# A change to a kernel

A Trainium2 kernel in Tile for eight cores. Each change is traced through the code before it is run; then its result is given, and at the end why.

## The reference

~~~python
import numpy as np
import jax
import jax.numpy as jnp
def _softmax(x, axis=-1):
    return jax.nn.softmax(x, axis=axis)
def _gelu(x):
    return jax.nn.gelu(x, approximate=True)
def _silu(x):
    return jax.nn.silu(x)
def _sigmoid(x):
    return jax.nn.sigmoid(x)
def _layernorm(x, axis=-1, eps=1e-05):
    m = jnp.mean(x, axis=axis, keepdims=True)
    v = jnp.var(x, axis=axis, keepdims=True)
    return (x - m) / jnp.sqrt(v + eps)
def _scatter_add(tgt, idx, src, axis=0):
    return tgt.at[idx].add(src)
def _segment_sum(src, seg, n):
    return jax.ops.segment_sum(src, seg, n)
kernel_name = 'mk_prb_d1_jaxref_r4_0970cb'
def setup_float32(seed: int=0):
    np.random.seed(seed)
    _w = jnp.asarray
    def _L0_attn_setup():
        import jax, jax.numpy as jnp
        import numpy as np
        B, L, D = (2, 512, 256)
        H, HD = (16, 64)
        LD = 64
        key = jax.random.key(0)
        ks = jax.random.split(key, 6)
        s = lambda fan_in: 1.0 / np.sqrt(fan_in)
        x_bld = jax.random.normal(ks[0], (B, L, D), dtype=jnp.float32)
        Wq = jax.random.normal(ks[1], (D, H, HD), dtype=jnp.float32) * s(D)
        Wkv_down = jax.random.normal(ks[2], (D, LD), dtype=jnp.float32) * s(D)
        Wk_up = jax.random.normal(ks[3], (LD, H, HD), dtype=jnp.float32) * s(LD)
        Wv_up = jax.random.normal(ks[4], (LD, H, HD), dtype=jnp.float32) * s(LD)
        Wout = jax.random.normal(ks[5], (H, HD, D), dtype=jnp.float32) * s(H * HD)
        return {'x_bld': x_bld, 'Wq': Wq, 'Wkv_down': Wkv_down, 'Wk_up': Wk_up, 'Wv_up': Wv_up, 'Wout': Wout}
    _L0_attn_in = _L0_attn_setup()
    def _L0_ffn_setup():
        import jax, jax.numpy as jnp
        import numpy as np
        D_MODEL = 256
        key = jax.random.key(0)
        k_x, k_w, k_a1, k_a2 = jax.random.split(key, 4)
        x = jax.random.normal(k_x, (4, 512, D_MODEL), dtype=jnp.float32)
        weight = jax.random.normal(k_w, (D_MODEL, D_MODEL), dtype=jnp.float32) * 0.02
        aux_weight1 = jax.random.normal(k_a1, (D_MODEL, D_MODEL), dtype=jnp.float32) * 0.02
        aux_weight2 = jax.random.normal(k_a2, (D_MODEL, D_MODEL), dtype=jnp.float32) * 0.02
        bias = jnp.zeros((D_MODEL,), dtype=jnp.float32)
        return {'x': x, 'weight': weight, 'aux_weight1': aux_weight1, 'aux_weight2': aux_weight2, 'bias': bias}
    _L0_ffn_in = _L0_ffn_setup()
    _d = {'L0_attn_x_bld': _L0_attn_in['x_bld'], 'L0_attn_Wq': _L0_attn_in['Wq'], 'L0_attn_Wkv_down': _L0_attn_in['Wkv_down'], 'L0_attn_Wk_up': _L0_attn_in['Wk_up'], 'L0_attn_Wv_up': _L0_attn_in['Wv_up'], 'L0_attn_Wout': _L0_attn_in['Wout'], 'L0_ffn_weight': _L0_ffn_in['weight'], 'L0_ffn_aux_weight1': _L0_ffn_in['aux_weight1'], 'L0_ffn_aux_weight2': _L0_ffn_in['aux_weight2'], 'L0_ffn_bias': _L0_ffn_in['bias']}
    _x0 = _d['L0_attn_x_bld']
    _d['L0_attn_x_bld'] = jax.random.normal(jax.random.fold_in(jax.random.key(0), 1), (8, 1024, 256), dtype=_x0.dtype)
    del _x0
    return _d
def reference_float32(L0_attn_x_bld, L0_attn_Wq, L0_attn_Wkv_down, L0_attn_Wk_up, L0_attn_Wv_up, L0_attn_Wout, L0_ffn_weight, L0_ffn_aux_weight1, L0_ffn_aux_weight2, L0_ffn_bias):
    def _L0_attn_ref(x_bld, Wq, Wkv_down, Wk_up, Wv_up, Wout):
        import jax, jax.numpy as jnp
        import numpy as np
        B, L, D = (2, 512, 256)
        H, HD = (16, 64)
        LD = 64
        q_blhd = jnp.einsum('bld,dhk->blhk', x_bld, Wq)
        latent_bll = jnp.einsum('bld,dc->blc', x_bld, Wkv_down)
        k_blhd = jnp.einsum('blc,chk->blhk', latent_bll, Wk_up)
        v_blhd = jnp.einsum('blc,chk->blhk', latent_bll, Wv_up)
        attn = jnp.einsum('bqhd,bkhd->bhqk', q_blhd, k_blhd) / jnp.sqrt(jnp.asarray(HD, dtype=x_bld.dtype))
        l = x_bld.shape[1]
        mask = (jnp.arange(l)[None, :] <= jnp.arange(l)[:, None])[None, None]
        neg_inf = jnp.finfo(attn.dtype).min
        attn = jax.nn.softmax(jnp.where(mask, attn, neg_inf), axis=-1)
        y_blhd = jnp.einsum('bhqk,bkhd->bqhd', attn, v_blhd)
        return jnp.einsum('bqhd,hdo->bqo', y_blhd, Wout)
    def _L0_ffn_ref(x, weight, aux_weight1, aux_weight2, bias):
        import jax, jax.numpy as jnp
        import numpy as np
        D_MODEL = 256
        h = jnp.einsum('btc,cd->btd', x, weight)
        h = jnp.einsum('btc,cd->btd', h, aux_weight1)
        h = jnp.einsum('btc,cd->btd', h, aux_weight2)
        return jnp.tanh(h + bias)
    x = L0_attn_x_bld
    xn = _layernorm(x, axis=-1)
    x = x + _L0_attn_ref(xn, L0_attn_Wq, L0_attn_Wkv_down, L0_attn_Wk_up, L0_attn_Wv_up, L0_attn_Wout) + _L0_ffn_ref(xn, L0_ffn_weight, L0_ffn_aux_weight1, L0_ffn_aux_weight2, L0_ffn_bias)
    return x
_drawn_inputs = setup_float32
def setup_float32(seed=0):
    import zlib
    import numpy as np
    out = dict(_drawn_inputs(seed))
    spreads = {'L0_ffn_bias': (0.0, 0.1)}
    factors = {}
    for name, (base, spread) in spreads.items():
        noise = np.random.default_rng([zlib.crc32(name.encode()), seed]).standard_normal(out[name].shape)
        drawn = base * np.exp(spread * noise) if base else spread * noise
        out[name] = jnp.asarray(drawn.astype(out[name].dtype))
    for name, factor in factors.items():
        out[name] = (out[name] * factor).astype(out[name].dtype)
    return out
def setup_inputs():
    return {k: jnp.asarray(v).astype(jnp.bfloat16) for k, v in setup_float32(0).items()}
def reference(**inputs):
    out = reference_float32(**{k: v.astype(jnp.float32) for k, v in inputs.items()})
    return jax.tree.map(lambda v: v.astype(jnp.bfloat16), out)
~~~

## The kernel

This version passes the check below.

~~~python
from contextlib import ExitStack
import concourse.tile as tile
from concourse import bass, mybir
from concourse.libnrt import PhysicalAddress
from concourse.replica_groups import get_dma_mask_from_physical, logical_to_physical_core_id
BF = mybir.dt.bfloat16
F32 = mybir.dt.float32
ACT = mybir.ActivationFunctionType
ALU = mybir.AluOpType
ET = mybir.EngineType
NC = 4
ORDER = (3, 2, 1, 0)
LAST = ORDER[-1]
WIDE = (3, 2)
def input_shard_spec():
    return {"L0_attn_x_bld": (("core_a", "core_b", "hbm"), None, None)}
def kernel(tc, ins, outs):
    nc = tc.nc
    x = ins["L0_attn_x_bld"]
    out = outs[0]
    with (
        tc.sbuf_pool(name="const", bufs=1) as cp,
        tc.sbuf_pool(name="work", bufs=2) as wp,
        tc.sbuf_pool(name="pp", bufs=12) as pp,
        tc.psum_pool(name="ps", bufs=1) as sps,
        tc.psum_pool(name="po", bufs=1) as ops,
        tc.psum_pool(name="pm", bufs=1) as mps,
    ):
        msgs = [[2 * c, 2 * c + 1] for c in ORDER[:-1]] + [[2 * LAST], [2 * LAST + 1]]
        recv = [cp.tile([128, 8, len(m), 256], BF, name=f"recv{i}") for i, m in enumerate(msgs)]
        with tc.collective(replica_groups=[list(range(8))], shared_outs=[r[:] for r in recv], sems=NC + 1) as cc:
            with tc.manual_schedule(engines={ET.PE, ET.Activation, ET.DVE, ET.Pool}):
                body(tc, nc, cc, ins, x, out, recv, cp, wp, pp, sps, ops, mps)
def body(tc, nc, cc, ins, x, out, recv, cp, wp, pp, sps, ops, mps):
    warm = cp.tile([128, 512], BF, name="warm")
    nc.vector.memset(warm[:], 0.0)
    x_sb = cp.tile([128, 8, 256], BF, name="x_sb")
    xr = x[0].rearrange("(t p) d -> p t d", p=128)
    kw_sb = cp.tile([64, 1024], BF, name="kw_sb")
    wv_sb = cp.tile([64, 1024], BF, name="wv_sb")
    wq_sb = cp.tile([128, 2, 1024], BF, name="wq_sb")
    wqr = ins["L0_attn_Wq"].rearrange("(c p) h k -> p c (h k)", p=128)
    wd_sb = cp.tile([128, 2, 2, 64], BF, name="wd_sb")
    wdr = ins["L0_attn_Wkv_down"].rearrange("(c p) l -> p c l", p=128)
    wo_sb = cp.tile([128, 8, 256], BF, name="wo_sb")
    w1_sb = cp.tile([128, 2, 256], BF, name="w1_sb")
    w2_sb = cp.tile([128, 2, 256], BF, name="w2_sb")
    w3_sb = cp.tile([128, 2, 256], BF, name="w3_sb")
    bias_sb = cp.tile([128, 256], BF, name="bias_sb")
    ident = cp.tile([128, 128], BF, name="ident")
    def ld_x(i, eng):
        eng.dma_start(out=x_sb[:, 2 * i:2 * i + 2, :], in_=xr[:, 2 * i:2 * i + 2, :])
    ld_x(3, nc.sync)
    nc.scalar.dma_start(out=kw_sb[:], in_=ins["L0_attn_Wk_up"].rearrange("c h k -> c (h k)"))
    ld_x(0, nc.sync)
    nc.scalar.dma_start(out=wq_sb[:, :, 0:512], in_=wqr[:, :, 0:512])
    ld_x(1, nc.sync)
    nc.scalar.dma_start(out=wd_sb[:, :, 0, :], in_=wdr)
    ld_x(2, nc.sync)
    nc.sync.dma_start(out=wq_sb[:, :, 512:1024], in_=wqr[:, :, 512:1024])
    nc.sync.dma_start(out=wv_sb[:], in_=ins["L0_attn_Wv_up"].rearrange("c h k -> c (h k)"))
    nc.sync.dma_start(out=wo_sb[:], in_=ins["L0_attn_Wout"].rearrange("(j s) k o -> (s k) j o", s=2))
    nc.sync.dma_start(out=w1_sb[:], in_=ins["L0_ffn_weight"].rearrange("(c p) o -> p c o", p=128))
    nc.sync.dma_start(out=w2_sb[:], in_=ins["L0_ffn_aux_weight1"].rearrange("(c p) o -> p c o", p=128))
    nc.sync.dma_start(out=w3_sb[:], in_=ins["L0_ffn_aux_weight2"].rearrange("(c p) o -> p c o", p=128))
    nc.sync.dma_start(out=bias_sb[:], in_=ins["L0_ffn_bias"][None, :].to_broadcast([128, 256]))
    nhalf = cp.tile([128, 2], F32, name="nhalf")
    nc.gpsimd.memset(nhalf[:], -0.5)
    nc.gpsimd.memset(ident[:], 1.0)
    nc.gpsimd.affine_select(out=ident[:], in_=ident[:], pattern=[[-1, 128]], compare_op=ALU.is_equal,
                            fill=0.0, base=0, channel_multiplier=1)
    wkbd = cp.tile([128, 8, 128], BF, name="wkbd")
    wvbd = cp.tile([128, 8, 128], BF, name="wvbd")
    nc.vector.memset(wkbd[:], 0.0)
    nc.vector.memset(wvbd[:], 0.0)
    lat_aug = cp.tile([128, 8, 65], BF, name="lat_aug")
    nc.vector.memset(lat_aug[:, :, 64:65], 1.0)
    flip = [0]
    def stage(shape, dt):
        flip[0] += 1
        n = ("m", "s0", "o", "s1", "s2")[flip[0] % 5]
        return {"m": mps, "o": ops, "s2": s2ps}.get(n, sps).tile(shape, dt, name=n)
    bank = ["m"]
    def misc(shape, dt):
        return {"m": mps, "o": ops}.get(bank[0], late_pool[0]).tile(shape, dt, name=bank[0])
    late_pool = [None]
    wide = ExitStack()
    s2ps = wide.enter_context(tc.psum_pool(name="ps2", bufs=1))
    narrow = ExitStack()
    def split_slot():
        wide.close()
        late_pool[0] = narrow.enter_context(tc.psum_pool(name="pl", bufs=1))
    st = cp.tile([128, 8, 6], F32, name="st")
    mv = cp.tile([128, 8, 2], F32, name="mv")
    rstd = cp.tile([128, 8, 1], F32, name="rstd")
    xn = cp.tile([128, 8, 256], BF, name="xn")
    xnT = cp.tile([128, 2, 1024], BF, name="xnT")
    def ln_stats(i):
        for t in (2 * i, 2 * i + 1):
            nc.vector.bn_stats(out=st[:, t, :], in_=x_sb[:, t, :])
            nc.vector.bn_aggr(out=mv[:, t, :], in_=st[:, t, :])
        t2 = slice(2 * i, 2 * i + 2)
        nc.gpsimd.tensor_scalar_add(rstd[:, t2, :], mv[:, t2, 1:2], 1e-5)
        nc.gpsimd.tensor_tensor(out=rstd[:, t2, :], in0=rstd[:, t2, :], in1=nhalf[:, :, None], op=ALU.pow)
    def ln_norm(i, eng):
        for t in (2 * i, 2 * i + 1):
            eng.tensor_scalar(out=xn[:, t, :], in0=x_sb[:, t, :], scalar1=mv[:, t, 0:1],
                              scalar2=rstd[:, t, :], op0=ALU.subtract, op1=ALU.mult)
    def evac(eng, out_, in_):
        if eng == "A":
            nc.scalar.copy(out=out_, in_=in_)
        else:
            nc.vector.tensor_copy(out=out_, in_=in_)
    def xn_t(i, alloc, eng):
        pt = alloc([128, 2, 2, 128], BF)
        for c in range(2):
            for k in range(2):
                nc.tensor.transpose(pt[:, c, k, :], xn[:, 2 * i + k, c * 128:(c + 1) * 128], ident[:])
        evac(eng, xnT[:, :, i * 256:(i + 1) * 256], pt[:].rearrange("p c k q -> p c (k q)"))
    wqT = cp.tile([128, 8, 2, 128], BF, name="wqT")
    wqk = cp.tile([128, 2, 8, 128], BF, name="wqk")
    wvo = cp.tile([128, 8, 256], BF, name="wvo")
    w12T = cp.tile([128, 2, 256], BF, name="w12T")
    w1T = cp.tile([128, 2, 256], BF, name="w1T")
    wf = cp.tile([128, 2, 256], BF, name="wf")
    xf = cp.tile([128, 8, 256], F32, name="xf")
    def kv_t(dst, src, alloc, engs):
        pt = alloc([128, 8, 64], BF)
        for j in range(8):
            nc.tensor.transpose(pt[:, j, :], src[:, j * 128:(j + 1) * 128], ident[0:64, 0:64])
        for a in range(2):
            for s in range(2):
                h = slice(s * 64, s * 64 + 64)
                evac(engs[a], dst[h, 4 * a:4 * a + 4, h], pt[h, 4 * a:4 * a + 4, :])
    def wq_t(jj, alloc, eng):
        pt = alloc([128, 2, 2, 128], BF)
        for k in range(2):
            for c in range(2):
                nc.tensor.transpose(pt[:, k, c, :], wq_sb[:, c, (2 * jj + k) * 128:(2 * jj + k + 1) * 128], ident[:])
        evac(eng, wqT[:, 2 * jj:2 * jj + 2].rearrange("p a b c -> p (a b c)"), pt[:].rearrange("p a b c -> p (a b c)"))
    def wqk_mm(half, c, alloc, eng):
        pw = alloc([128, 4, 128], F32)
        for i in range(4):
            j = 4 * half + i
            nc.tensor.matmul(pw[:, i, :], lhsT=wqT[:, j, c, :], rhs=wkbd[:, j, :], start=True, stop=True)
        evac(eng, wqk[:, c, 4 * half:4 * half + 4, :], pw[:])
    latT = cp.tile([128, 1024], BF, name="latT")
    def lat(i, alloc, engs):
        pl = alloc([128, 384], F32)
        q = slice(i * 256, i * 256 + 256)
        for c in range(2):
            nc.tensor.matmul(pl[:, 0:256], lhsT=wd_sb[:, c, :, :].rearrange("p a l -> p (a l)"),
                             rhs=xnT[:, c, q], start=(c == 0), stop=(c == 1))
        for k in range(2):
            t = 2 * i + k
            for c in range(2):
                nc.tensor.matmul(pl[:, 256 + 64 * k:320 + 64 * k], lhsT=xnT[:, c, t * 128:(t + 1) * 128],
                                 rhs=wd_sb[:, c, 0, :], start=(c == 0), stop=(c == 1))
        evac(engs[0], latT[:, q], pl[:, 0:256])
        evac(engs[1], lat_aug[:, 2 * i:2 * i + 2, 0:64], pl[:, 256:384].rearrange("p (a b) -> p a b", a=2))
    def wvo_mm(i, eng="D"):
        pw = misc([128, 2, 256], F32)
        for k in range(2):
            nc.tensor.matmul(pw[:, k, :], lhsT=wvbd[:, 2 * i + k, :], rhs=wo_sb[:, 2 * i + k, :], start=True, stop=True)
        evac(eng, wvo[:, 2 * i:2 * i + 2], pw[:])
    def w1_t():
        pt = misc([128, 2, 2, 128], BF)
        for c in range(2):
            for k in range(2):
                nc.tensor.transpose(pt[:, k, c, :], w1_sb[:, c, k * 128:(k + 1) * 128], ident[:])
        nc.vector.tensor_copy(out=w1T[:].rearrange("p a b -> p (a b)"), in_=pt[:].rearrange("p a b c -> p (a b c)"))
    def wf_mm(dst, lh, rh):
        pw = misc([128, 2, 256], F32)
        for m in range(2):
            for c in range(2):
                nc.tensor.matmul(pw[:, m, :], lhsT=lh[:, c, m * 128:(m + 1) * 128], rhs=rh[:, c, :],
                                 start=(c == 0), stop=(c == 1))
        nc.vector.tensor_copy(out=dst[:], in_=pw[:])
    hbs = {}
    def ffn_a(i):
        pf = misc([128, 2, 256], F32)
        for k in range(2):
            for c in range(2):
                t = 2 * i + k
                nc.tensor.matmul(pf[:, k, :], lhsT=xnT[:, c, t * 128:(t + 1) * 128], rhs=wf[:, c, :],
                                 start=(c == 0), stop=(c == 1))
        hbs[i] = cp.tile([128, 2, 256], F32, name=f"hb{i}")
        nc.vector.tensor_add(hbs[i][:], pf[:], bias_sb[:, None, :].to_broadcast([128, 2, 256]))
    def ffn_b(i):
        nc.scalar.activation(out=hbs[i][:], in_=hbs[i][:], func=ACT.Tanh)
        nc.gpsimd.tensor_add(xf[:, 2 * i:2 * i + 2, :], hbs[i][:], x_sb[:, 2 * i:2 * i + 2, :])
    qT = cp.tile([128, NC, 8, 256], BF, name="qT")
    def qproj(c, j, eng="D", alloc=misc):
        pq = alloc([128, 2, 256], F32)
        for i in range(2):
            for k in range(2):
                nc.tensor.matmul(pq[:, i, :], lhsT=wqk[:, k, j + i, :], rhs=xnT[:, k, c * 256:(c + 1) * 256],
                                 start=(k == 0), stop=(k == 1))
        evac(eng, qT[:, c, j:j + 2, :], pq[:])
    rall = cp.tile([128, NC, 8, 2, 2], F32, name="rall")
    outt = cp.tile([128, NC, 2, 256], BF, name="outt")
    ons = {c: cp.tile([128, 2, 8, 128], BF, name=f"on{c}") for c in range(NC)}
    oTs = {c: cp.tile([128, 8, 256], BF, name=f"oT{c}") for c in range(NC)}
    def y_half(c, qb):
        py = misc([128, 256], F32)
        for j in range(8):
            nc.tensor.matmul(py[:], lhsT=oTs[c][:, j, qb * 128:(qb + 1) * 128], rhs=wvo[:, j, :],
                             start=(j == 0), stop=(j == 7))
        nc.vector.tensor_add(outt[:, c, qb], py[:], xf[:, 2 * c + qb, :])
    def send(ci, c, tt):
        lo, hi = tt[0] - 2 * c, tt[-1] - 2 * c + 1
        for arm in tc.SwitchCoreId([ET.Pool, ET.SP], n=128):
            me = arm.logical % 8
            base = arm.logical - me
            dst = logical_to_physical_core_id(base, arm.node_id_4)
            dpa = PhysicalAddress.from_phys(dst, node_id=arm.node_id_4)
            if me == 0:
                orr = out.rearrange("b (t p) d -> p b t d", p=128)
                nc.sync.dma_start(out=orr[:, 0, tt[0]:tt[-1] + 1, :], in_=outt[:, c, lo:hi])
            else:
                mask = get_dma_mask_from_physical(arm.pa.phys, dst)
                cc.remote_dma(recv[ci][:, me], outt[:, c, lo:hi], remote_sem=cc.sems[ci],
                              pid=dpa.pnc, routing_id=dpa.rid, dma_engine_mask=mask)
    def receive(ci, tt, engs):
        for arm in tc.SwitchCoreId([ET.Pool, ET.SP, ET.Activation], n=128):
            me = arm.logical % 8
            base = arm.logical - me
            dst = logical_to_physical_core_id(base, arm.node_id_4)
            if me == 0:
                cc.wait_entry_barrier(synchronizes=[recv[ci][:]])
                inc = 0
                for r in range(1, 8):
                    p = logical_to_physical_core_id(base + r, arm.node_id_4)
                    inc += bin(get_dma_mask_from_physical(p, dst)).count("1")
                cc.wait_inc(cc.sems[ci], inc, acquire=[recv[ci][:]])
                orr = out.rearrange("b (t p) d -> p b t d", p=128)
                for i, t in enumerate(tt):
                    engs[i].dma_start(out=orr[:, 1:8, t, :], in_=recv[ci][:, 1:8, i, :])
    def s_part(c, j, g, n):
        sp = (s2ps if n == 2 else sps).tile([128, 2, 512], F32, name=f"s{n}")
        pt = pp.tile([128, 2, 512], BF, name="pt")
        if g < c:
            blocks = [(2 * g, 0, 0), (2 * g + 1, 256, 0)]
            w = 512
        else:
            blocks = [(2 * c, 0, 0), (2 * c + 1, 256, 128)]
            w = 384
        for kb, col, q0 in blocks:
            for s in range(2):
                h = slice(s * 64, s * 64 + 64)
                nc.tensor.matmul(sp[:, s, col:col + 256 - q0], lhsT=latT[h, kb * 128:(kb + 1) * 128],
                                 rhs=qT[h, c, j, q0:256], start=True, stop=True)
        nc.scalar.activation(out=pt[:, :, 0:w], in_=sp[:, :, 0:w], func=ACT.Exp, scale=0.125)
        if g == c:
            v = pt[:].rearrange("p s (b q) -> p s b q", b=2)[:, :, :, 0:128]
            nc.gpsimd.affine_select(out=v, in_=v, pattern=[[0, 2], [0, 2], [1, 128]], compare_op=ALU.is_ge,
                                    fill=0.0, base=0, channel_multiplier=-1)
        return pt, blocks
    pos = {}
    seen = {}
    def pv_part(c, j, pt, blocks):
        first = (c, j) not in pos
        if first:
            pos[c, j] = misc([128, 2, 2, 65], F32)
            seen[c, j] = 0
        po = pos[c, j]
        for kb, col, q0 in blocks:
            for qb in range(q0 // 128, 2):
                for s in range(2):
                    o = col + qb * 128 - q0
                    nc.tensor.matmul(po[:, qb, s, :], lhsT=pt[:, s, o:o + 128], rhs=lat_aug[:, kb, :],
                                     start=first, stop=True, skip_group_check=True)
                    first = False
        seen[c, j] += 1
        if seen[c, j] == c + 1:
            nc.vector.reciprocal(out=rall[:, c, j], in_=po[:, :, :, 64])
            nc.vector.tensor_mul(ons[c][:, :, j, :].rearrange("p b (s k) -> p b s k", s=2), po[:, :, :, 0:64],
                                 rall[:, c, j][:, :, :, None].to_broadcast([128, 2, 2, 64]))
            return True
        return False
    def tr(c, j, n=2):
        pt = misc([128, n, 256], BF)
        for i in range(n):
            for qb in range(2):
                nc.tensor.transpose(pt[:, i, qb * 128:(qb + 1) * 128], ons[c][:, qb, j + i, :], ident[:])
        nc.vector.tensor_copy(out=oTs[c][:, j:j + n, :], in_=pt[:, :, :])
    ws = s2ps.tile([128, 2, 512], F32, name="s2")
    for _ in range(6):
        nc.tensor.matmul(ws[:, 0, :], lhsT=warm[:, 0:128], rhs=warm[:], start=True, stop=True)
    def dummy(n):
        pd = mps.tile([128, 256], F32, name="m")
        for _ in range(n):
            nc.tensor.matmul(pd[:], lhsT=warm[:, 0:128], rhs=warm[:, 0:256], start=True, stop=True)
    ln_stats(3)
    kv_t(wkbd, kw_sb, stage, "AA")
    wq_t(0, stage, "A")
    wq_t(1, stage, "A")
    ln_stats(0)
    nc.gpsimd.tensor_copy(out=wd_sb[:, :, 1, :], in_=wd_sb[:, :, 0, :])
    ln_norm(3, nc.vector)
    xn_t(3, stage, "A")
    ln_stats(1)
    wqk_mm(0, 0, stage, "A")
    wqk_mm(0, 1, stage, "A")
    ln_norm(0, nc.vector)
    xn_t(0, stage, "A")
    ln_stats(2)
    lat(3, stage, "DD")
    qproj(3, 0, "A", stage)
    ln_norm(1, nc.vector)
    lat(0, stage, "DD")
    xn_t(1, stage, "A")
    ln_norm(2, nc.vector)
    ylast = []
    def y_last(j):
        if not ylast:
            ylast.append(late_pool[0].tile([128, 2, 256], F32, name="p"))
        for qb in range(2):
            nc.tensor.matmul(ylast[0][:, qb, :], lhsT=oTs[LAST][:, j, qb * 128:(qb + 1) * 128], rhs=wvo[:, j, :],
                             start=(j == 0 and qb == 0), stop=(j == 7), skip_group_check=True)
    G = []
    for c in ORDER:
        for j in range(8):
            G += [(c, j, g) for g in [c] + list(range(c))]
    B = [G[i:i + 2] for i in range(0, len(G), 2)]
    nb = len(B)
    start = {c: min(b for b in range(nb) if any(g[0] == c for g in B[b])) for c in ORDER}
    X2PE, PE2X, SW, COL = 0.16, 0.20, 0.217, 0.000513
    T = {"pe": 9.2, "A": 9.2, "D": 9.8, "Pool": 9.2}
    rdy = {("q", ORDER[0], 0): 9.2, ("q", ORDER[0], 1): 9.2, ("lat", 3): 9.2, ("lat", 0): 9.8, "xn1": 9.8, "xn3": 9.0,
           "xn0": 9.0, "wq0": 9.0, "wo": 10.0, "w1": 10.5}
    free = {"o": 9.2, "m": 9.2, 0: 9.2, 1: 9.2, 2: 9.2}
    fillers = []
    phase = [0]
    def F(name, cols, f, deps, evs, outs):
        fillers.append(dict(name=name, cost=cols * COL, f=f, deps=deps, evs=evs, outs=outs, ph=phase[0]))
    def L(f, *a):
        return lambda: f(*a)
    def q_fill(c, j):
        F(f"q{c}{j}", 1024, L(qproj, c, j), [f"xn{c}", "wqk%d" % (j // 4)] if j >= 4 else [f"xn{c}"], [("D", 0.6)],
          [("q", c, j), ("q", c, j + 1)])
    def lat_fill(i):
        F(f"lat{i}", 768, L(lat, i, misc, "DD"), [f"xn{i}"], [("D", 0.331), ("D", 0.2)], [("lat", i)])
    c1, c2, c3 = (start[c] for c in ORDER[1:])
    lat_fill(1)
    F("xn2", 512, L(xn_t, 2, misc, "D"), [], [("D", 0.331)], ["xn2"])
    lat_fill(2)
    F("wqt2", 512, L(wq_t, 2, misc, "D"), [], [("D", 0.331)], ["wqt2"])
    q_fill(ORDER[0], 2)
    F("wqt3", 512, L(wq_t, 3, misc, "D"), [], [("D", 0.331)], ["wqt3"])
    F("wqk10", 512, L(wqk_mm, 1, 0, misc, "D"), ["wqt2", "wqt3"], [("D", 0.598)], ["wqk10"])
    F("wqk11", 512, L(wqk_mm, 1, 1, misc, "D"), ["wqt2", "wqt3"], [("D", 0.598)], ["wqk1"])
    q_fill(ORDER[0], 4)
    q_fill(ORDER[0], 6)
    F("kvt", 1000, L(kv_t, wvbd, wv_sb, misc, "DD"), ["wo"], [("D", 0.8)], ["wvbd"])
    F("w1t", 512, L(w1_t), ["w1"], [("D", 0.331)], ["w1T"])
    F("wvo0", 512, L(wvo_mm, 0), ["wvbd"], [("D", 0.598)], ["wvo0"])
    F("w12", 1024, L(wf_mm, w12T, w2_sb, w1T), ["w1T"], [("D", 0.598)], ["w12"])
    F("wvo1", 512, L(wvo_mm, 1), ["wvbd"], [("D", 0.598)], ["wvo1"])
    F("wf", 1024, L(wf_mm, wf, w12T, w3_sb), ["w12"], [("D", 0.598)], ["wf"])
    for j in (0, 2, 4, 6):
        q_fill(ORDER[1], j)
    def ffn_fill(i):
        F(f"ffn{i}", 1024, L(ffn_a, i), ["wf", f"xn{i}"], [("D", 0.598)], [("hb", i)])
    def y_fill(c, qb):
        F(f"y{c}{qb}", 2048, L(y_half, c, qb), ["wvo", ("xf", c)] + [("oT", c, j) for j in range(8)],
          [("D", 0.335)], [("y", c, qb)])
    phase[0] = 1
    F("wvo2", 512, L(wvo_mm, 2), ["wvbd"], [("D", 0.598)], ["wvo2"])
    F("wvo3", 512, L(wvo_mm, 3), ["wvbd"], [("D", 0.598)], ["wvo"])
    ffn_fill(ORDER[0])
    q_fill(ORDER[2], 0)
    y_fill(ORDER[0], 0)
    q_fill(ORDER[2], 2)
    y_fill(ORDER[0], 1)
    q_fill(ORDER[2], 4)
    q_fill(ORDER[2], 6)
    ffn_fill(ORDER[1])
    ffn_fill(ORDER[2])
    phase[0] = 2
    q_fill(ORDER[3], 0)
    y_fill(ORDER[1], 0)
    q_fill(ORDER[3], 2)
    y_fill(ORDER[1], 1)
    q_fill(ORDER[3], 4)
    ffn_fill(ORDER[3])
    q_fill(ORDER[3], 6)
    phase[0] = 3
    y_fill(ORDER[2], 0)
    y_fill(ORDER[2], 1)
    phases = [(1, c1 - 1, [f for f in fillers if f["ph"] == 0]), (c1, c2 - 2, [f for f in fillers if f["ph"] == 1]),
              (c2, c3 - 1, [f for f in fillers if f["ph"] == 2]), (c3, nb - 2, [f for f in fillers if f["ph"] == 3])]
    for b0, b1, fs in phases:
        tot, acc = sum(f["cost"] for f in fs), 0.0
        for f in fs:
            acc += f["cost"]
            f["dl"] = b0 + (b1 - b0) * acc / tot
    def run_evs(pe_end, evs, outs):
        t = pe_end
        for e, us in evs:
            T[e] = max(T[e], pe_end + PE2X) + us
            t = max(t, T[e])
        for o in outs:
            rdy[o] = t
        return t
    pvq, nextS = [], 0
    trq, yq = [], []
    hbq = list(ORDER)
    sendq = [(k, ORDER[k]) for k in range(NC - 1)]
    recvq = []
    left = {}
    def housekeeping():
        if hbq:
            i = hbq[0]
            if ("hb", i) in rdy and rdy["hb", i] + 0.3 <= T["A"]:
                hbq.pop(0)
                ffn_b(i)
                T["A"] += 0.52
                T["Pool"] = max(T["Pool"], T["A"] + 0.18) + 1.1
                rdy["xf", i] = T["Pool"]
        if sendq:
            k, c = sendq[0]
            if all(("y", c, qb) in rdy and rdy["y", c, qb] + 0.3 <= T["pe"] for qb in range(2)):
                sendq.pop(0)
                send(k, c, (2 * c, 2 * c + 1))
                recvq.append((T["pe"] + 4.5, k, c))
        if recvq and recvq[0][0] <= T["pe"]:
            _, k, c = recvq.pop(0)
            receive(k, (2 * c, 2 * c + 1), (nc.sync, nc.sync))
    while nextS < nb or pvq or trq or yq or fillers:
        housekeeping()
        pe = T["pe"]
        cand = []
        if nextS < nb and len(pvq) < 7:
            gs = B[nextS]
            need = [("q", g[0], g[1]) for g in gs] + [("lat", g[2]) for g in gs]
            slots = [0, 1, 2] if gs[0][0] in WIDE else [0, 1]
            slots = sorted(slots, key=lambda n: free[n])[:len(gs)]
            if all(n in rdy for n in need):
                st = max([pe] + [rdy[n] + X2PE for n in need] + [free[slots[0]] + X2PE, free[slots[-1]] + X2PE - 0.37])
                cand.append((st - 0.35, 0, st, "S", slots))
        if "p" not in free and nextS < nb and B[nextS][0][0] not in WIDE:
            split_slot()
            free["p"] = free["q"] = free[2]
        gen = [n for n in "omqp" if n in free and (n != "p" or not (nextS >= nb or B[nextS][0][0] == LAST))]
        bk = min(gen, key=lambda n: free[n])
        bt = free[bk] + X2PE
        if pvq:
            g, pt, blocks, ready = pvq[0]
            st = max(pe, ready + X2PE, bt if g[:2] not in pos else 0)
            cand.append((st - (1.0 if len(pvq) > 3 else 0.3), 1, st, "PV", None))
        if trq and trq[0][0] == LAST:
            c, j = trq[0]
            st = max(pe, rdy["on", c, j] + X2PE, bt)
            cand.append((st - 0.3, 2, st, "T1", None))
        elif len(trq) > 1:
            c, j = trq[0]
            st = max(pe, rdy["on", c, j + 1] + X2PE, bt)
            cand.append((st - 0.1 - 0.3 * (len(trq) - 2), 2, st, "T2", None))
        if yq and "wvo" in rdy:
            st = max(pe, rdy["oT", LAST, yq[0]] + X2PE, free["p"] + X2PE)
            cand.append((st - 0.05, 3, st, "Y", None))
        cur = ORDER.index(B[min(nextS, nb - 1)][0][0])
        for f in fillers:
            if f["ph"] > cur:
                break
            if all(d in rdy for d in f["deps"]):
                st = max([pe, bt] + [rdy[d] + X2PE for d in f["deps"]])
                bonus = 1.5 if f["dl"] <= nextS else 0.0
                cand.append((st - bonus, 4, st, "F", f))
                break
        if not cand:
            raise RuntimeError("scheduler is stuck")
        _, _, st, kind, arg = min(cand, key=lambda z: z[:3])
        if kind == "S":
            t = st + SW / 2
            for g, n in zip(gs, arg):
                pt, blocks = s_part(*g, n)
                diag = g[2] == g[0]
                t = max(t, free[n] + X2PE) + (0.197 if diag else 0.262)
                T["A"] = max(T["A"], t + PE2X) + (0.691 if diag else 0.904)
                free[n] = T["A"]
                ready = T["A"]
                if diag:
                    T["Pool"] = max(T["Pool"], T["A"] + 0.18) + 0.58
                    ready = T["Pool"]
                pvq.append((g, pt, blocks, ready))
            pvq.sort(key=lambda z: (ORDER.index(z[0][0]), z[0][1], z[0][2] == z[0][0]))
            T["pe"] = t + SW / 2
            nextS += 1
        elif kind == "PV":
            g, pt, blocks, ready = pvq.pop(0)
            if g[:2] not in pos:
                bank[0] = bk
                left[g[:2]] = bk
                free[bk] = 1e9
            T["pe"] = st + (0.2 if g[2] == g[0] else 0.266)
            if pv_part(g[0], g[1], pt, blocks):
                t = run_evs(T["pe"], [("D", 0.22), ("D", 0.335)], [("on",) + g[:2]])
                free[left[g[:2]]] = t
                trq.append(g[:2])
        elif kind == "T1":
            c, j = trq.pop(0)
            T["pe"] = st + 0.132
            bank[0] = bk
            tr(c, j, 1)
            yq.append(j)
            free[bk] = run_evs(T["pe"], [("D", 0.198)], [("oT", c, j)])
        elif kind == "T2":
            c, j = trq.pop(0)
            trq.pop(0)
            T["pe"] = st + 0.264
            bank[0] = bk
            tr(c, j)
            free[bk] = run_evs(T["pe"], [("D", 0.331)], [("oT", c, j), ("oT", c, j + 1)])
        elif kind == "Y":
            y_last(yq.pop(0))
            T["pe"] = st + 0.263
        else:
            fillers.remove(arg)
            bank[0] = bk
            arg["f"]()
            T["pe"] = st + arg["cost"]
            free[bk] = run_evs(T["pe"], arg["evs"], arg["outs"])
    while sendq or recvq or hbq:
        T["pe"] += 1.0
        T["A"] = max(T["A"], T["pe"])
        housekeeping()
    c = LAST
    for qb in range(2):
        nc.vector.tensor_add(outt[:, c, qb], ylast[0][:, qb, :], xf[:, 2 * c + qb, :])
        send(NC - 1 + qb, c, (2 * c + qb,))
    receive(NC - 1, (2 * c,), (nc.sync,))
    receive(NC, (2 * c + 1,), (nc.scalar,))
    narrow.close()
~~~

## The check

Each version is built for the chip and then run in the instruction-level simulator with its race detector on. The run must end, and the outputs must be finite and agree with the reference within bounds. A version can fail by a data race, a semaphore race, a deadlock, NaN or inf, wrong values, a read of memory that it has not written, or a refusal by the build. The simulator fills memory that was never written with NaN and refuses most reads of bytes that still belong to an earlier tile. Tile gives a tile its slot at its first write; tiles of one tag take their slots in the order in which the code first writes them, while other ready work may be reordered; a deadlock over slots is found when the kernel is built. The race detector takes semaphore waits and drains, with what follows from them, as order. Queue order serves between TensorE's matmuls and transposes, except in the row-tile case below; on another engine it does not order a compute instruction's write after an earlier compute instruction's read, whatever the distance. It also counts as data races, when nothing orders them, two engines on one PSUM bank and 32-partition quadrant, reads included; two matmuls from different row tiles of one tiling mode into one bank and quadrant; and two Pool instructions in which different Q7 cores both read or both write the same 16 partitions, the cores being counted from each operand's start partition. A wait on an engine's compute instruction covers its earlier compute instructions. Most reads of SBUF or PSUM bytes last written under another tensor's name are refused, padding included.

## Change 1, to the kernel above

~~~diff
--- before.py
+++ after.py
@@ -8,9 +8,11 @@
 ACT = mybir.ActivationFunctionType
 ALU = mybir.AluOpType
 ET = mybir.EngineType
+AX = mybir.AxisListType
 NC = 4
 ORDER = (3, 2, 1, 0)
 LAST = ORDER[-1]
+R_LO, R_HI = 1e-30, 1e18
 WIDE = (3, 2)
 def input_shard_spec():
     return {"L0_attn_x_bld": (("core_a", "core_b", "hbm"), None, None)}
@@ -18,20 +20,139 @@
     nc = tc.nc
     x = ins["L0_attn_x_bld"]
     out = outs[0]
+    msgs = [[2 * c, 2 * c + 1] for c in ORDER[:-1]] + [[2 * LAST], [2 * LAST + 1]]
+    with tc.sbuf_pool(name="const", bufs=1) as cp:
+        recv = [cp.tile([128, 8, 256 * len(m) + (16 if m is msgs[-1] else 0)], BF, name=f"recv{i}")
+                for i, m in enumerate(msgs)]
+        recvx = cp.tile([128, 8, 2048], BF, name="recvx")
+        flags = recv[NC][:, :, 256:272]
+        nc.gpsimd.memset(flags, 1.0)
+        with (
+            tc.sbuf_pool(name="pp", bufs=9) as pp,
+            tc.psum_pool(name="ps", bufs=1) as sps,
+            tc.psum_pool(name="po", bufs=1) as ops,
+            tc.psum_pool(name="pm", bufs=1) as mps,
+            tc.collective(replica_groups=[list(range(8))], shared_outs=[r[:] for r in recv] + [recvx[:]],
+                          sems=NC + 2) as cc,
+            tc.manual_schedule(engines={ET.PE, ET.Activation, ET.DVE, ET.Pool}),
+        ):
+            t = body(tc, nc, cc, ins, x, out, recv, recvx, cp, pp, sps, ops, mps)
+        guard(tc, nc, cp, out, recv[NC], recvx, t)
+def guard(tc, nc, cp, out, last, recvx, t):
+    lim = cp.tile([128, 4], F32, name="lim")
+    bad = cp.tile([128, 1], F32, name="bad")
+    one = cp.tile([128, 1], F32, name="one")
+    cnt = cp.tile([1, 1], mybir.dt.int32, name="cnt")
+    f = last[:, :, 256:272].bitcast(F32)
+    nc.vector.memset(one[:], 1.0)
+    nc.vector.tensor_reduce(out=lim[:, 0:1], in_=f[:, :, 0:4], axis=AX.XY, op=ALU.min)
+    nc.vector.tensor_reduce(out=lim[:, 1:2], in_=f[:, :, 4:8], axis=AX.XY, op=ALU.max)
+    nc.vector.tensor_scalar(out=lim[:, 2:3], in0=lim[:, 0:1], scalar1=R_LO, scalar2=None, op0=ALU.is_ge)
+    nc.vector.scalar_tensor_tensor(out=bad[:], in0=lim[:, 1:2], scalar=R_HI, in1=lim[:, 2:3], op0=ALU.is_le, op1=ALU.mult)
+    with tc.psum_pool(name="pg", bufs=1) as gps:
+        pc = gps.tile([1, 1], F32, name="pc")
+        nc.tensor.matmul(pc[:], lhsT=bad[:], rhs=one[:], start=True, stop=True)
+        nc.vector.tensor_copy(out=cnt[:], in_=pc[:])
+    good = nc.values_load(cnt[0:1, 0:1], skip_runtime_bounds_check_because="only compared, never an address")
+    with tc.If(good < 128):
+        exact(tc, nc, out, recvx, t)
+def exact(tc, nc, out, recvx, t):
     with (
-        tc.sbuf_pool(name="const", bufs=1) as cp,
-        tc.sbuf_pool(name="work", bufs=2) as wp,
-        tc.sbuf_pool(name="pp", bufs=12) as pp,
-        tc.psum_pool(name="ps", bufs=1) as sps,
-        tc.psum_pool(name="po", bufs=1) as ops,
-        tc.psum_pool(name="pm", bufs=1) as mps,
+        tc.sbuf_pool(name="fb", bufs=1) as fp,
+        tc.psum_pool(name="fs", bufs=1) as fs,
+        tc.psum_pool(name="fm", bufs=1) as fm,
     ):
-        msgs = [[2 * c, 2 * c + 1] for c in ORDER[:-1]] + [[2 * LAST], [2 * LAST + 1]]
-        recv = [cp.tile([128, 8, len(m), 256], BF, name=f"recv{i}") for i, m in enumerate(msgs)]
-        with tc.collective(replica_groups=[list(range(8))], shared_outs=[r[:] for r in recv], sems=NC + 1) as cc:
-            with tc.manual_schedule(engines={ET.PE, ET.Activation, ET.DVE, ET.Pool}):
-                body(tc, nc, cc, ins, x, out, recv, cp, wp, pp, sps, ops, mps)
-def body(tc, nc, cc, ins, x, out, recv, cp, wp, pp, sps, ops, mps):
+        ident, wqk, wvo, wd_sb, wf, bias_sb = t["ident"], t["wqk"], t["wvo"], t["wd_sb"], t["wf"], t["bias_sb"]
+        nc.vector.tensor_copy(out=recvx[:, 0, :], in_=t["x_sb"][:].rearrange("p a b -> p (a b)"))
+        xw = fp.tile([128, 1, 2048], BF, name="xw")
+        xn = fp.tile([128, 256], BF, name="fxn")
+        xnT, latT, lat_aug, xf = t["xnT"], t["latT"], t["lat_aug"], t["xf"]
+        st = fp.tile([128, 6], F32, name="fst")
+        mv = fp.tile([128, 2], F32, name="fmv")
+        rs = fp.tile([128, 1], F32, name="frs")
+        yacc = fp.tile([128, 8, 256], F32, name="yacc")
+        wj = fp.tile([128, 2, 1, 128], BF, name="wj")
+        wvj = fp.tile([128, 1, 256], BF, name="wvj")
+        qj = fp.tile([128, 1024], BF, name="qj")
+        ss = fp.tile([128, 1024], F32, name="ss")
+        nm = fp.tile([128, 1], F32, name="nm")
+        p = fp.tile([128, 1024], BF, name="fp")
+        pT = fp.tile([128, 128], BF, name="fpT")
+        r = fp.tile([128, 1], F32, name="fr")
+        on = fp.tile([128, 128], BF, name="fon")
+        oT = fp.tile([128, 128], BF, name="foT")
+        hb = fp.tile([128, 256], F32, name="fhb")
+        ob = fp.tile([128, 8, 256], BF, name="ob")
+        with tc.For_i(0, 8, 1) as b:
+            nc.vector.tensor_copy(out=xw[:], in_=recvx[:, bass.ds(b, 1), :])
+            for i in range(8):
+                xt = xw[:, 0, i * 256:(i + 1) * 256]
+                nc.vector.bn_stats(out=st[:], in_=xt)
+                nc.vector.bn_aggr(out=mv[:], in_=st[:])
+                nc.gpsimd.tensor_scalar_add(rs[:], mv[:, 1:2], 1e-5)
+                nc.gpsimd.tensor_tensor(out=rs[:], in0=rs[:], in1=t["nhalf"][:, 0:1], op=ALU.pow)
+                nc.vector.tensor_scalar(out=xn[:], in0=xt, scalar1=mv[:, 0:1], scalar2=rs[:], op0=ALU.subtract,
+                                        op1=ALU.mult)
+                tok = slice(i * 128, (i + 1) * 128)
+                for c in range(2):
+                    pt = fm.tile([128, 128], BF, name="t")
+                    nc.tensor.transpose(pt[:], xn[:, c * 128:(c + 1) * 128], ident[:])
+                    nc.vector.tensor_copy(out=xnT[:, c, tok], in_=pt[:])
+                pl = fm.tile([128, 256], F32, name="m")
+                for c in range(2):
+                    nc.tensor.matmul(pl[:, 0:128], lhsT=wd_sb[:, c].rearrange("p a l -> p (a l)"), rhs=xnT[:, c, tok],
+                                     start=(c == 0), stop=(c == 1))
+                nc.vector.tensor_copy(out=latT[:, tok], in_=pl[:, 0:128])
+                pl = fm.tile([128, 256], F32, name="m")
+                for c in range(2):
+                    nc.tensor.matmul(pl[:, 0:64], lhsT=xnT[:, c, tok], rhs=wd_sb[:, c, 0, :], start=(c == 0), stop=(c == 1))
+                nc.vector.tensor_copy(out=lat_aug[:, i, 0:64], in_=pl[:, 0:64])
+                pl = fm.tile([128, 256], F32, name="m")
+                for c in range(2):
+                    nc.tensor.matmul(pl[:], lhsT=xnT[:, c, tok], rhs=wf[:, c, :], start=(c == 0), stop=(c == 1))
+                nc.vector.tensor_add(hb[:], pl[:], bias_sb[:])
+                nc.scalar.activation(out=hb[:], in_=hb[:], func=ACT.Tanh)
+                nc.vector.tensor_add(yacc[:, i, :], hb[:], xt)
+            with tc.For_i(0, 8, 1) as j:
+                nc.vector.tensor_copy(out=wj[:], in_=wqk[:, :, bass.ds(j, 1), :])
+                nc.vector.tensor_copy(out=wvj[:], in_=wvo[:, bass.ds(j, 1), :])
+                for i in range(4):
+                    pl = fm.tile([128, 256], F32, name="m")
+                    for c in range(2):
+                        nc.tensor.matmul(pl[:], lhsT=wj[:, c, 0, :], rhs=xnT[:, c, i * 256:(i + 1) * 256],
+                                         start=(c == 0), stop=(c == 1))
+                    nc.vector.tensor_copy(out=qj[:, i * 256:(i + 1) * 256], in_=pl[:])
+                for qt in range(8):
+                    nk = (qt + 1) * 128
+                    for s in range(2):
+                        h = slice(s * 64, s * 64 + 64)
+                        sp = fs.tile([128, 1024], F32, name="sp")
+                        for k0 in range(0, nk, 512):
+                            k1 = min(nk, k0 + 512)
+                            nc.tensor.matmul(sp[:, k0:k1], lhsT=qj[h, qt * 128:(qt + 1) * 128], rhs=latT[h, k0:k1],
+                                             start=True, stop=True)
+                        nc.scalar.activation(out=ss[:, 0:nk], in_=sp[:, 0:nk], func=ACT.Copy, scale=0.125)
+                        nc.gpsimd.affine_select(out=ss[:, nk - 128:nk], in_=ss[:, nk - 128:nk], pattern=[[-1, 128]],
+                                                compare_op=ALU.is_ge, fill=-3.0e38, base=0, channel_multiplier=1)
+                        nc.vector.tensor_reduce(out=nm[:], in_=ss[:, 0:nk], axis=AX.X, op=ALU.max, negate=True)
+                        nc.scalar.activation(out=p[:, 0:nk], in_=ss[:, 0:nk], func=ACT.Exp, bias=nm[:])
+                        po = fm.tile([128, 65], F32, name="o")
+                        for kb in range(qt + 1):
+                            pt = fm.tile([128, 128], BF, name="t")
+                            nc.tensor.transpose(pt[:], p[:, kb * 128:(kb + 1) * 128], ident[:])
+                            nc.vector.tensor_copy(out=pT[:], in_=pt[:])
+                            nc.tensor.matmul(po[:], lhsT=pT[:], rhs=lat_aug[:, kb, :], start=(kb == 0), stop=(kb == qt))
+                        nc.vector.reciprocal(out=r[:], in_=po[:, 64:65])
+                        nc.vector.tensor_scalar_mul(on[:, h], po[:, 0:64], r[:])
+                    pt = fm.tile([128, 128], BF, name="t")
+                    nc.tensor.transpose(pt[:], on[:], ident[:])
+                    nc.vector.tensor_copy(out=oT[:], in_=pt[:])
+                    pl = fm.tile([128, 256], F32, name="m")
+                    nc.tensor.matmul(pl[:], lhsT=oT[:], rhs=wvj[:, 0, :], start=True, stop=True)
+                    nc.vector.tensor_add(yacc[:, qt, :], pl[:], yacc[:, qt, :])
+            nc.vector.tensor_copy(out=ob[:], in_=yacc[:])
+            nc.sync.dma_start(out=out[bass.ds(b, 1)].rearrange("b (t p) d -> p (b t) d", p=128), in_=ob[:])
+def body(tc, nc, cc, ins, x, out, recv, recvx, cp, pp, sps, ops, mps):
     warm = cp.tile([128, 512], BF, name="warm")
     nc.vector.memset(warm[:], 0.0)
     x_sb = cp.tile([128, 8, 256], BF, name="x_sb")
@@ -199,8 +320,12 @@
         evac(eng, qT[:, c, j:j + 2, :], pq[:])
     rall = cp.tile([128, NC, 8, 2, 2], F32, name="rall")
     outt = cp.tile([128, NC, 2, 256], BF, name="outt")
-    ons = {c: cp.tile([128, 2, 8, 128], BF, name=f"on{c}") for c in range(NC)}
-    oTs = {c: cp.tile([128, 8, 256], BF, name=f"oT{c}") for c in range(NC)}
+    on2 = [cp.tile([128, 2, 8, 128], BF, name=f"on{i}") for i in range(2)]
+    oT2 = [cp.tile([128, 8, 256], BF, name=f"oT{i}") for i in range(2)]
+    ons = {c: on2[ORDER.index(c) % 2] for c in range(NC)}
+    oTs = {c: oT2[ORDER.index(c) % 2] for c in range(NC)}
+    outl = cp.tile([128, 272], BF, name="outl")
+    lims = outl[:, 256:272].bitcast(F32)
     def y_half(c, qb):
         py = misc([128, 256], F32)
         for j in range(8):
@@ -216,10 +341,12 @@
             dpa = PhysicalAddress.from_phys(dst, node_id=arm.node_id_4)
             if me == 0:
                 orr = out.rearrange("b (t p) d -> p b t d", p=128)
-                nc.sync.dma_start(out=orr[:, 0, tt[0]:tt[-1] + 1, :], in_=outt[:, c, lo:hi])
+                nc.sync.dma_start(out=orr[:, 0, tt[0]:tt[-1] + 1, :],
+                                  in_=outl[:, None, 0:256] if ci == NC else outt[:, c, lo:hi])
             else:
                 mask = get_dma_mask_from_physical(arm.pa.phys, dst)
-                cc.remote_dma(recv[ci][:, me], outt[:, c, lo:hi], remote_sem=cc.sems[ci],
+                src = outl[:] if ci == NC else outt[:, c, lo:hi].rearrange("p a b -> p (a b)")
+                cc.remote_dma(recv[ci][:, me], src, remote_sem=cc.sems[ci],
                               pid=dpa.pnc, routing_id=dpa.rid, dma_engine_mask=mask)
     def receive(ci, tt, engs):
         for arm in tc.SwitchCoreId([ET.Pool, ET.SP, ET.Activation], n=128):
@@ -235,7 +362,31 @@
                 cc.wait_inc(cc.sems[ci], inc, acquire=[recv[ci][:]])
                 orr = out.rearrange("b (t p) d -> p b t d", p=128)
                 for i, t in enumerate(tt):
-                    engs[i].dma_start(out=orr[:, 1:8, t, :], in_=recv[ci][:, 1:8, i, :])
+                    engs[i].dma_start(out=orr[:, 1:8, t, :], in_=recv[ci][:, 1:8, i * 256:(i + 1) * 256])
+                if ci == NC:
+                    nc.gpsimd.tensor_copy(out=recv[NC][:, 0, 256:272], in_=outl[:, 256:272])
+    def send_x():
+        for arm in tc.SwitchCoreId([ET.Pool], n=128):
+            me = arm.logical % 8
+            base = arm.logical - me
+            dst = logical_to_physical_core_id(base, arm.node_id_4)
+            dpa = PhysicalAddress.from_phys(dst, node_id=arm.node_id_4)
+            if me != 0:
+                mask = get_dma_mask_from_physical(arm.pa.phys, dst)
+                cc.remote_dma(recvx[:, me], x_sb[:].rearrange("p a b -> p (a b)"), remote_sem=cc.sems[NC + 1],
+                              pid=dpa.pnc, routing_id=dpa.rid, dma_engine_mask=mask)
+    def receive_x():
+        for arm in tc.SwitchCoreId([ET.Pool], n=128):
+            me = arm.logical % 8
+            base = arm.logical - me
+            dst = logical_to_physical_core_id(base, arm.node_id_4)
+            if me == 0:
+                cc.wait_entry_barrier(synchronizes=[recvx[:]])
+                inc = 0
+                for r in range(1, 8):
+                    p = logical_to_physical_core_id(base + r, arm.node_id_4)
+                    inc += bin(get_dma_mask_from_physical(p, dst)).count("1")
+                cc.wait_inc(cc.sems[NC + 1], inc, acquire=[recvx[:]])
     def s_part(c, j, g, n):
         sp = (s2ps if n == 2 else sps).tile([128, 2, 512], F32, name=f"s{n}")
         pt = pp.tile([128, 2, 512], BF, name="pt")
@@ -408,7 +559,8 @@
     hbq = list(ORDER)
     sendq = [(k, ORDER[k]) for k in range(NC - 1)]
     recvq = []
-    left = {}
+    left, nrm = {}, {}
+    sent_x = []
     def housekeeping():
         if hbq:
             i = hbq[0]
@@ -424,6 +576,12 @@
                 sendq.pop(0)
                 send(k, c, (2 * c, 2 * c + 1))
                 recvq.append((T["pe"] + 4.5, k, c))
+        if nextS >= 8 and not sent_x:
+            sent_x.append(1)
+            send_x()
+        if nextS >= start[ORDER[2]] and len(sent_x) == 1:
+            sent_x.append(1)
+            receive_x()
         if recvq and recvq[0][0] <= T["pe"]:
             _, k, c = recvq.pop(0)
             receive(k, (2 * c, 2 * c + 1), (nc.sync, nc.sync))
@@ -498,6 +656,13 @@
             if pv_part(g[0], g[1], pt, blocks):
                 t = run_evs(T["pe"], [("D", 0.22), ("D", 0.335)], [("on",) + g[:2]])
                 free[left[g[:2]]] = t
+                nrm[g[0]] = nrm.get(g[0], 0) + 1
+                if nrm[g[0]] == 8:
+                    k = ORDER.index(g[0])
+                    ra = rall[:, g[0]].rearrange("p a b c -> p (a b c)")
+                    nc.vector.tensor_reduce(out=lims[:, k:k + 1], in_=ra, axis=AX.X, op=ALU.min)
+                    nc.vector.tensor_reduce(out=lims[:, 4 + k:5 + k], in_=ra, axis=AX.X, op=ALU.max)
+                    T["D"] += 0.25
                 trq.append(g[:2])
         elif kind == "T1":
             c, j = trq.pop(0)
@@ -528,8 +693,10 @@
         housekeeping()
     c = LAST
     for qb in range(2):
-        nc.vector.tensor_add(outt[:, c, qb], ylast[0][:, qb, :], xf[:, 2 * c + qb, :])
+        nc.vector.tensor_add(outl[:, 0:256] if qb else outt[:, c, 0], ylast[0][:, qb, :], xf[:, 2 * c + qb, :])
         send(NC - 1 + qb, c, (2 * c + qb,))
     receive(NC - 1, (2 * c,), (nc.sync,))
     receive(NC, (2 * c + 1,), (nc.scalar,))
     narrow.close()
+    return dict(ident=ident, wqk=wqk, wvo=wvo, wd_sb=wd_sb, wf=wf, bias_sb=bias_sb, x_sb=x_sb, xnT=xnT, latT=latT,
+                lat_aug=lat_aug, xf=xf, nhalf=nhalf)
~~~

### Trace

1. Hunks in order.
- Constants: `AX`, `R_LO`, `R_HI`.
- `kernel`: `recv` becomes flat, and the last message gains 16 bf16 columns. `recvx` is new, `pp` drops from 12 to 9, semaphores go from 5 to 6, and `guard` follows the collective.
- `guard`/`exact`: limits, a count matmul, a register load, and a fallback under `tc.If`.
- `body`: `ons`/`oTs` become two buffers each, and `outl`/`lims` are added.
- `send`/`receive`: flat shapes, and a Pool copy of the flags.
- `send_x`/`receive_x`: semaphore index 5, tile `recvx`.
- Loop: `nrm` triggers two reduces per chunk. The last output half goes to `outl`, and a dict is returned.

2. Space, bytes per partition. `recv` is 3×8192 + 4096 + 4352 = 33024, and `recvx` is 32768. The body's tiles are about 107100, with `qT` 16384, `xf` 8192, four `hb` 8192, and `on2` and `oT2` 8192 each. `const` is therefore about 172900. Adding `pp` at 9×2048 = 18432 gives about 191300. In the fallback `pp` is closed and `fb` takes about 28000 (`yacc` 8192, `xw`, `ss` and `ob` 4096 each), about 200900 in all. The Trainium skill puts usable SBUF near 208 KiB, which is 212992, so about 12 KB remain.

3. PSUM. The body's pools are closed before `guard`; `narrow.close()` and `wide.close()` cover the late ones. `pg` takes one bank and closes. `exact` takes two banks for `sp` and one each for `t`, `m`, `o`: five of eight. Each matmul output stays inside one bank, since `k0` steps by 512.

4. Can nine `pt` slots lock? `S` is taken only with `len(pvq) < 7` and adds two, so at most 8 tiles await their PV. The sort delays a diagonal group: with chunk 3, allocations n..n+7 made and n+1..n+3 popped, five wait and n+8, n+9 are added. Live tiles number seven, and a free pool of nine holds them. Were slots strictly rotated, n+9 would await the PV of n. That PV is the queue head, and PE reaches it without needing the exp of n+9, since the score matmul fills `sp`, not `pt`. No cycle appears from the printed order.

5. Does sharing `on`/`oT` lose data? `ORDER.index(c) % 2` pairs chunks 3 with 1 and 2 with 0. Writes of `ons[1]` come after chunk 2's whole pass. `trq` is first in, first out, and T2 gains priority with its length, so chunk 3's transposes are traced by then. `oTs[3]` is read by `y_half(3, qb)`, fillers of phase 1 with deadlines up to `c2 - 2`; `tr(1, ...)` follows `c2`. `oTs[2]` is read in phase 2, due before `c3 - 1`, and `tr(0, 0)` needs chunk 0's first finished PV. Once traced in that order, Tile's tracking makes the later write wait. The margin is several batches plus a bonus of 1.5, so old data should be consumed first.

6. Who writes `lims`? At the eighth normalised j of chunk c, k = 0..3, DVE writes columns k and 4+k. `rall[:, c]` flattens to 32 contiguous fp32, all written by the eight reciprocals. After chunk 0 all eight columns exist. `outl[:, 0:256]` is written by the qb = 1 add before `send(NC, ...)`, so the remote DMA reads 272 written columns. The bitcast starts at byte 512, aligned for fp32, and row pitch 272 is even.

7. Who writes the guard's bytes? On cores 1..7 the memset of `flags` puts 1.0 in bf16, which as fp32 is 0x3F803F80, about 1.002: inside both limits. On core 0 rows 1..7 come from the peers, and row 0 from `nc.gpsimd.tensor_copy(out=recv[NC][:, 0, 256:272], in_=outl[:, 256:272])`. Every row is defined on every core.

8. Can the memset race with a peer's write on core 0? It is traced before `tc.collective` takes `recv` as `shared_outs`, and the peer's write follows the collective's entry. The tile is handed to the collective by name, so the dependence is at least visible to Tile.

9. That bf16 copy handles halves of fp32 words. A low half may have all exponent bits set and so look like a bf16 NaN or infinity. With 8 low halves by 128 partitions, about 4 per core are expected. The final fp32 keeps its high half, so for limits far from `R_LO` and `R_HI` the comparison cannot change. Whether a same-dtype copy of such a pattern is reported is not shown; the Trainium skill does not say. The risk stays open.

10. Semaphore counting for x. `send_x` raises `cc.sems[NC + 1]`, index 5 of 6, with one send per peer, by the bits of its mask. `receive_x` sums mask bits over r = 1..7 as `receive` does, and no other message uses that semaphore. `send_x` is called at `nextS >= 8`, `receive_x` at `start[1]`, later in each Pool stream. `x_sb` is not rewritten. Senders never wait for core 0's receive, so no cycle forms.

11. Receive shapes. `recv[ci][:, 1:8, i*256:(i+1)*256]` is [128, 7, 256], matching `orr[:, 1:8, t, :]`. For core 0, `outl[:, None, 0:256]` is [128, 1, 256], matching one tile of `out`. The Pool copy touches columns 256..271 of row 0, disjoint from the outgoing DMA.

12. The guard's arithmetic. The reduces over XY take [128, 8, 4] fp32 in SBUF. `bad` is the product of two comparisons, 1 per good partition. The fp32 matmul of [128,1] by [128,1] gives 128, and DVE copies it from PSUM to int32. The reciprocals of softmax sums on this data lie far within 1e-30..1e18, so `good < 128` is false on all cores and the fallback does not run.

13. Build legality of the fallback. Pool operations touch only SBUF (`rs`, `ss`), PSUM is read by DVE and ACT, and transposes write bf16 tiles. In `"b (t p) d -> p (b t) d"` b has size 1, so the merge is regular. Register offsets index middle dimensions only. `bn_stats` and `pow` follow the forms used in `body`. No printed line breaks a rule.

14. Weighing. Nothing certain was found. The riskiest new access is the bf16 handling of fp32 limits in `outl[:, 256:272]`, whose bytes are all written by the eight reduces; an alarm over NaN patterns there is the first way to fail. Next comes the flags memset against peers' writes, then reuse of `oT2`, closed by the phase deadlines. The forecast is that the version passes.

Verdict before the run: it passes the check (chance of passing: 62 in 100).

### Result

The version produced NaN or inf.

~~~text
concourse.bass_interp.WorkerFailure: Worker process crashed during simulation: 2 (exit code 1), 3 (exit code 1), 5 (exit code 1), 6 (exit code 1), 7 (exit code 1), 8 (exit code 1)
Worker 2 raised bass_rust.NonfiniteError: outl_181 has 3 nan elements, 0.008616727941176471%
(The other workers' errors are in this exception's `raised`, and on stderr.)
~~~

## Trying a fix

Step 9 found this fault. The message's 3 NaN elements of outl_181, 0.0086%, are 3 of 128 x 272 bf16 values: halves of fp32 limits. Worker 2's reader is likely cc.remote_dma. The repair tried here stores real bf16 limits, for remote and Pool copies alike.

~~~diff
--- before.py
+++ after.py
@@ -44,5 +44,5 @@
     one = cp.tile([128, 1], F32, name="one")
     cnt = cp.tile([1, 1], mybir.dt.int32, name="cnt")
-    f = last[:, :, 256:272].bitcast(F32)
+    f = last[:, :, 256:272]
     nc.vector.memset(one[:], 1.0)
     nc.vector.tensor_reduce(out=lim[:, 0:1], in_=f[:, :, 0:4], axis=AX.XY, op=ALU.min)
@@ -326,5 +326,6 @@
     oTs = {c: oT2[ORDER.index(c) % 2] for c in range(NC)}
     outl = cp.tile([128, 272], BF, name="outl")
-    lims = outl[:, 256:272].bitcast(F32)
+    lims = cp.tile([128, 8], F32, name="lims")
+    nc.vector.memset(outl[:, 264:272], 1.0)
     def y_half(c, qb):
         py = misc([128, 256], F32)
@@ -693,4 +694,5 @@
         housekeeping()
     c = LAST
+    nc.vector.tensor_copy(out=outl[:, 256:264], in_=lims[:])
     for qb in range(2):
         nc.vector.tensor_add(outl[:, 0:256] if qb else outt[:, c, 0], ylast[0][:, qb, :], xf[:, 2 * c + qb, :])
~~~

The eight limits stay fp32 in their own tile and are converted once, before the last send; columns 264 to 271 hold 1.0, so all 272 columns are written finite bf16 values. The guard reads columns 0:4 and 4:8 of that bf16 view, and rounding cannot matter against bounds of 1e-30 and 1e18. The new tile takes 32 bytes per partition. The remaining risk is a fault behind the old stop, in the flag rows, the register load or the untaken branch. Chance of passing: 77 in 100.

The patched version passed the check.

The pass confirms that bf16 limits end the alarm; the patched version was not run on a chip. The patch cures the fault, giving up the limits' low 16 bits. "rounding cannot matter" is too strong: a limit within half a bf16 step of `R_LO` or `R_HI` can cross it. A separate `F32` message for the limits was another place, untried. No run tested a hunk alone.

## Why change 1 failed

The check fails a version for NaN or inf, and the message's percentage counts `outl` as 128 x 272 bf16 elements, the view that `src = outl[:]` reads, so every bit pattern read through that view has to be a finite bf16 value. Before the change the sends carried `outt`, whose elements were each written as bf16 by the adds.

On a chip the DMA would carry the bytes and `guard` would read them back as sound fp32, so only the checker objects.

The trace in hindsight. Step 9 found the mechanism and the right count, "about 4 per core are expected", but tied it to core 0's Pool copy and left it open. With about four patterns expected per core, a core with none is rare (about 2%), so the risk was near certain, not a tail risk.

Step 6 quoted the other reader, "the remote DMA reads 272 written columns", and checked only that the bytes were written, not the dtype under which they are read. `src = outl[:]` on seven cores, beside the `BF` in `outl = cp.tile([128, 272], BF, name="outl")`, showed it before the run. Step 14 ranked this risk first and still forecast a pass.

The other suspicions, the `flags` memset and `oT2` reuse, stand unchanged in the patched version, which passes. Step 13's "Register offsets index middle dimensions only" is false, since `out[bass.ds(b, 1)]` offsets the leading dimension of the DRAM output; that line is unchanged in the patched version and did not cause this failure.

To carry over. When a change packs fp32 values by bitcast into a bf16 tile, list every later read of those bytes as bf16, DMA sources included, and count the low halves that spell NaN or inf. An expected count of several per core means this check will almost surely fail.
